# A change to a kernel

A Trainium2 kernel in raw Bass. Each change is traced through the code before it is run; then its result is given, and at the end why.

## The inputs

From the reference program:

~~~python
kernel_name = 'mk_lm_tower_d1_tok_ids768_r4_78cf5c'
~~~

The reference program's inputs, by name, type and shape:

~~~text
x: int32 [8, 512]
L0_tok_quantum_params: float32 [8000, 3, 6, 2]
L0_tok_post_w: float32 [192, 6]
L0_tok_post_b: float32 [192]
L0_attn_W_qkv: float32 [192, 576]
L0_attn_b_qkv: float32 [576]
L0_ffn_Wg: float32 [192, 8]
L0_ffn_W1: float32 [8, 192, 384]
L0_ffn_b1: float32 [8, 384]
L0_ffn_W2: float32 [8, 384, 192]
L0_ffn_b2: float32 [8, 192]
~~~

## The kernel

This version passes the check below. Parts that the changes do not touch are left out, as marked.

~~~python
import itertools
import math
from contextlib import ExitStack
import numpy as np
import concourse.bass as bass
from concourse import mybir
ALU = mybir.AluOpType
ACT = mybir.ActivationFunctionType
AX = mybir.AxisListType
F32 = mybir.dt.float32
I32 = mybir.dt.int32
U32 = mybir.dt.uint32
BF16 = mybir.dt.bfloat16
QUBITS = 6
LAYERS = 3
ANGLES = LAYERS * QUBITS * 2
EPS = 1e-5
ROUNDER = 1.5 * 2.0 ** 23
TWO_PI_HIGH = 6.28125
TWO_PI_LOW = 2 * math.pi - TWO_PI_HIGH
PI_BELOW = 3.1415925
CHUNK_BATCHES = (4, 4)
def build(nc, token_ids, angles, emb_two, emb_raw, qkv_w, gate_w, up_w, down_w, out):
    P = 128
    TOKENS = token_ids.shape[0] * token_ids.shape[1]
    BATCHES, SEQ = token_ids.shape
    D = qkv_w.shape[1] // 3
    D1 = D - P
    K1 = D1 + 1
    TILES = SEQ // P
    T = TOKENS // P
    E = gate_w.shape[1]
    HID = up_w.shape[1] // E
    HC = HID // P
    SCALE = 1.0 / math.sqrt(D)
    REGION = TOKENS + P
    STEP = 4
    BLOCKS = 2 * TOKENS // P + E - 1
    STEPS = -(-BLOCKS // STEP)
    ROWS = E * REGION + 2 * STEP * P
    RING = 4
    RESULTS = 8
    CHUNKS = len(CHUNK_BATCHES)
    LAST = [sum(CHUNK_BATCHES[:c + 1]) for c in range(CHUNKS)]
    TILE0 = [(LAST[c] - CHUNK_BATCHES[c]) * TILES for c in range(CHUNKS)]
    COUNT = [n * TILES for n in CHUNK_BATCHES]
    CT = max(COUNT)
    LATE = [LAST[c] - 2 for c in range(CHUNKS - 1)]
    ANGLE_TILES = (16, 11, 5)
    ANGLE_LAST = [sum(ANGLE_TILES[:p + 1]) for p in range(len(ANGLE_TILES))]
    ANGLE_CHUNK = (0, 1, 1)
    GATHERS_EARLY = 4
    FEATURE_BATCHES = (1, 3, 1, 3)
    FEATURE_LAST = [sum(FEATURE_BATCHES[:p + 1]) for p in range(len(FEATURE_BATCHES))]
    USED = ANGLES - QUBITS
    F = P // TILES
    PU = QUBITS + 1
    UNIT = 2 * QUBITS + 3
    GATE = UNIT + 1
    SHARE, DEST = UNIT + 1, UNIT + 2
    SHIFT = QUBITS + 2
    routed = nc.dram_tensor("routed", (ROWS, F), F32, kind="Internal").ap()
    ids_view = token_ids.rearrange("b (p j) -> p b j", j=TILES)
    out_rows = out.rearrange("b s d -> (b s) d")
    out_view = out.rearrange("b (p j) d -> b p (j d)", j=TILES)
    ctx = ExitStack()
    with ctx:
        def sb(name, shape, dt=F32):
            return ctx.enter_context(nc.sbuf_tensor(name, shape, dt))
        def sem(name):
            return ctx.enter_context(nc.semaphore(name))
        ids = sb("ids", [P, BATCHES, TILES], I32)
        theta_all = sb("theta_all", [P, T, ANGLES])
        angle_stages = sb("angle_stages", [P, 3, CT, ANGLES])
# ... lines 75 to 78 left out
        def table(name, *dims):
            return sb(name, [P, int(np.prod(dims)) * CT]), dims
# ... lines 81 to 109 left out
        before = sb("before", [P, P], BF16)
# ... lines 111 to 214 left out
        bank_a = ctx.enter_context(nc.psum_tensor("bank_a", [P, TILES, 512], F32))
        bank_b = ctx.enter_context(nc.psum_tensor("bank_b", [P, 2, 512], F32))
        bank_c = ctx.enter_context(nc.psum_tensor("bank_c", [P, 512], F32))
        bank_d = ctx.enter_context(nc.psum_tensor("bank_d", [P, 512], F32))
# ... lines 219 to 262 left out
        keys_done = sem("keys_done")
        keys_copied = sem("keys_copied")
        wt_done = sem("wt_done")
        wt_copied = sem("wt_copied")
# ... lines 267 to 269 left out
        queries_done = sem("queries_done")
        queries_copied = sem("queries_copied")
        st_done = sem("st_done")
        exp_done = sem("exp_done")
# ... lines 274 to 312 left out
        def blocks_of(s):
            return range(s * STEP, min(s * STEP + STEP, BLOCKS))
        def part_of(b):
            return [b < n for n in FEATURE_LAST].index(True)
        def part_tiles(p):
            c = [FEATURE_LAST[p] <= n for n in LAST].index(True)
            first = (FEATURE_LAST[p] - FEATURE_BATCHES[p]) * TILES
            return c, first, FEATURE_LAST[p] * TILES
        def angle_tiles(p):
            return ANGLE_CHUNK[p], ANGLE_LAST[p] - ANGLE_TILES[p], ANGLE_LAST[p]
        def of(entry, n):
            tensor, dims = entry
            names = "abcd"[0:len(dims)]
            return tensor[:, 0:int(np.prod(dims)) * n].rearrange(
                f"p ({' '.join(names)} t) -> p {' '.join(names)} t", **dict(zip(names, dims)))
# ... lines 328 to 379 left out
        def _(pool):
# ... lines 381 to 391 left out
            def gather_angles(first, last):
                for t in range(first, last):
                    b, j = divmod(t, TILES)
                    p = [t < n for n in ANGLE_LAST].index(True)
                    pool.indirect_dma_start(out=theta_all[:, t, :], out_offset=None, in_=angles,
                                            in_offset=bass.IndirectOffsetOnAxis(ids[:, b, j:j + 1], 0)
                                            ).then_inc(angles_in[p], 16)
# ... lines 399 to 402 left out
            def pstep(instruction):
                psteps[0] += 1
                instruction.then_inc(pair_step, 1)
            def pjoin():
                pool.wait_ge(pair_step, psteps[0])
# ... lines 408 to 431 left out
                pool.tensor_tensor(la[:, 2, :, 1], d2[:, 5:6].to_broadcast(two), r[:, 1, 0:3:2], ALU.mult)
                pool.tensor_tensor(lt[:, 0], lr[:, 0], r[:, 5, 2], ALU.mult)
                pool.tensor_tensor(lt[:, 1:6:4], lr[:, 4:6], r[:, 5, 2:3].to_broadcast(two), ALU.mult)
                pool.tensor_tensor(lt[:, 2:7:4], lr[:, 1:3], lv[:, 1:2].to_broadcast(two), ALU.mult)
                pool.tensor_tensor(lt[:, 3], lr[:, 3], lv[:, 1], ALU.mult)
                pstep(pool.tensor_tensor(lt[:, 7], lr[:, 6], lv[:, 0], ALU.mult))
                pjoin()
                pool.tensor_tensor(lt[:, 1], lr[:, 8], lt[:, 1], ALU.subtract)
                pool.tensor_tensor(lt[:, 5], lr[:, 7], lt[:, 5], ALU.add)
                pool.tensor_tensor(la[:, 1], la[:, 1], la[:, 2], ALU.add)
                pstep(pool.tensor_tensor(lcx[:, 0], r[:, 0, 0:4].rearrange("p (x z) t -> p x z t", x=2).unsqueeze(2).to_broadcast(
                    [P, 2, 2, 2, n]), la[:, 0].unsqueeze(3).to_broadcast([P, 2, 2, 2, n]), ALU.mult))
                pjoin()
                pool.tensor_tensor(lcx[:, 1, :, :, 0], r[:, 0, 1:6:4].unsqueeze(2).to_broadcast(four), la[:, 1], ALU.mult)
                pstep(pool.tensor_tensor(lcx[:, 1, :, :, 1], r[:, 0, 0:3:2].unsqueeze(2).to_broadcast(four), la[:, 1], ALU.mult))
                pjoin()
                pstep(pool.tensor_tensor(lc[:, 0], lc[:, 0], lc[:, 1], ALU.add))
                pjoin()
                pstep(pool.tensor_tensor(lc[:, 0], lc[:, 0], lt, ALU.mult))
                pjoin()
                pstep(pool.tensor_tensor(lc[:, 0, 0:4], lc[:, 0, 0:4], lc[:, 0, 4:8], ALU.add))
                pjoin()
                pstep(pool.tensor_tensor(lc[:, 0, 0:2], lc[:, 0, 0:2], lc[:, 0, 2:4], ALU.add))
                pjoin()
                pool.tensor_tensor(of(x_exp, n)[:, 5], lc[:, 0, 0], lc[:, 0, 1], ALU.add).then_inc(last_done, 1)
            def pair_strings(c):
                n = COUNT[c]
                r, t = of(bloch, n), of(turn, n)
                b, e, d2 = of(pair_b, n), of(pair_e, n), of(last_2, n)
                odd, tl = of(parity, n), of(tails, n)
                h, v = of(first_h, n), of(first_w, n)
                lr, lt, lv = of(last_r, n), of(last_t, n), of(last_v, n)
                la = of(last_a, n).rearrange("p k (x m) t -> p k x m t", x=2)
                lc = of(last_c, n)
                lcx = lc.rearrange("p k (x m z) t -> p k x m z t", x=2, m=2)
                s, d, x = of(pair_s, n), of(pair_d, n), of(x_exp, n)
                two, four = [P, 2, n], [P, 2, 2, n]
                pool.wait_ge(ring_ready, 1)
                pool.tensor_tensor(b[:, 3, :, 0], r[:, 0, 2:4], r[:, 1, 2:4], ALU.mult)
                pool.tensor_copy(b[:, 0:3, 0, 0], r[:, 3:6, 2])
                pool.tensor_tensor(odd[:, 1:5:3, 1], r[:, 0:3:2, 1], r[:, 1:4:2, 1], ALU.mult)
                pool.tensor_copy(odd[:, 0, 1], r[:, 0, 1])
                pool.tensor_tensor(h[:, 0:2], r[:, 1, 1:2].to_broadcast(two), r[:, 0, 2:4], ALU.mult)
                pool.tensor_tensor(h[:, 2:4], r[:, 1, 2:3].to_broadcast(two), r[:, 0, 1:4:2], ALU.mult)
                pool.tensor_tensor(e[:, 0, 0], r[:, 0, 2], r[:, 2, 2], ALU.mult)
                pool.tensor_tensor(e[:, 0, 5], r[:, 0, 3], r[:, 1, 3], ALU.mult)
                pool.tensor_tensor(e[:, 1:5, 6], r[:, 1:5, 1], r[:, 2:6, 2], ALU.mult)
                pool.tensor_copy(e[:, 1:5, 8], r[:, 2:6, 1])
                pool.tensor_tensor(lr.rearrange("p (a b) t -> p a b t", a=3),
                                         t[:, 5].unsqueeze(2).to_broadcast([P, 3, 3, n]),
                                         t[:, 0].unsqueeze(1).to_broadcast([P, 3, 3, n]), ALU.mult)
# ... lines 483 to 520 left out
                pjoin()
                pool.tensor_tensor(b[:, :, :, 1], r[:, 2:6, 1].unsqueeze(2).to_broadcast([P, 4, 2, n]), b[:, :, :, 0],
                                         ALU.mult)
                pool.tensor_tensor(e[:, 1:5, 6], e[:, 1:5, 6], b[:, :, 1, 0], ALU.mult)
                pool.tensor_tensor(lcx[:, 1, :, :, 0], r[:, 0, 1:6:4].unsqueeze(2).to_broadcast(four), la[:, 1], ALU.mult)
                pstep(pool.tensor_tensor(lcx[:, 1, :, :, 1], r[:, 0, 0:3:2].unsqueeze(2).to_broadcast(four), la[:, 1], ALU.mult))
                pjoin()
                for z in range(2):
                    pool.tensor_tensor(e[:, 1:5, 3 * z:3 * z + 3], r[:, 1:5, 2 + z].unsqueeze(2).to_broadcast(
                        [P, 4, 3, n]), b[:, :, z], ALU.mult)
                pstep(pool.tensor_tensor(lc[:, 0], lc[:, 0], lc[:, 1], ALU.add))
                pjoin()
                g = e.rearrange("p q (g b) t -> p q g b t", g=3)
                pool.tensor_tensor(g, g, t[:, 1:6].unsqueeze(2).to_broadcast([P, 5, 3, 3, n]), ALU.mult)
                pstep(pool.tensor_tensor(lc[:, 0], lc[:, 0], lt, ALU.mult))
                pjoin()
                pool.tensor_tensor(s, g[:, :, 0:2, 1], g[:, :, 0:2, 2], ALU.subtract)
                pool.tensor_tensor(d[:, :, 2], g[:, :, 2, 0], g[:, :, 2, 1], ALU.add)
                pstep(pool.tensor_tensor(lc[:, 0, 0:4], lc[:, 0, 0:4], lc[:, 0, 4:8], ALU.add))
                pjoin()
                pool.tensor_tensor(d[:, :, 0], g[:, :, 0, 0], s[:, :, 1], ALU.add)
                pool.tensor_tensor(d[:, :, 1], g[:, :, 1, 0], s[:, :, 0], ALU.subtract)
                pool.tensor_tensor(d[:, :, 2], d[:, :, 2], g[:, :, 2, 2], ALU.add)
                pstep(pool.tensor_tensor(lc[:, 0, 0:2], lc[:, 0, 0:2], lc[:, 0, 2:4], ALU.add))
                pjoin()
                pool.tensor_tensor(d, d, t[:, 0:5], ALU.mult)
                pstep(pool.tensor_tensor(x[:, 5], lc[:, 0, 0], lc[:, 0, 1], ALU.add))
                pjoin()
                pstep(pool.tensor_tensor(x[:, 0:5], d[:, :, 0], d[:, :, 1], ALU.add))
                pjoin()
                pstep(pool.tensor_tensor(x[:, 0:5], x[:, 0:5], d[:, :, 2], ALU.add))
                pjoin()
                pool.tensor_tensor(x, x, sin_of(c, 2, 0), ALU.mult).then_inc(pairs_done, 1)
            def rstd1(p):
                c, first, last = part_tiles(p)
                own = slice(first - TILE0[c], last - TILE0[c])
                pool.wait_ge(var1_done, c + 1)
                pool.tensor_tensor(rs1[:, own], ve1[:, own], minus_half[:, own], ALU.pow).then_inc(rs1_done, 1)
            def rstd2(b):
                pool.wait_ge(var2_done, b + 1)
                pool.tensor_tensor(rs2[:, :], ve2[:, :], minus_half[:, 0:TILES], ALU.pow).then_inc(rs2_done, 1)
            def scatter(b, k):
                pool.wait_ge(slot_done, b + 1)
                pool.wait_ge(gates_done, b + 1)
                hold(pool)
                for j in range(TILES):
                    pool.indirect_dma_start(
                        out=routed, out_offset=bass.IndirectOffsetOnAxis(slot[:, b, k, j:j + 1], 0),
                        in_=rows[:, b, k, j, :], in_offset=None).then_inc(scattered, 16)
            def constants():
                step(pool.iota(blk_i[:, :], [[1, BLOCKS]], base=0, channel_multiplier=0))
                step(pool.iota(exp_i[:, :], [[1, E]], base=0, channel_multiplier=0))
                pool.wait_ge(ones_done, 1)
                step(pool.affine_select(out=before_f[:, :], in_=ones[:, :], compare_op=ALU.is_gt, fill=0.0, base=0,
                                        pattern=[[1, P]], channel_multiplier=-1))
                pool.wait_ge(rows_clear, 1)
                step(pool.memset(rows[:, :, :, :, UNIT:UNIT + 1], 1.0))
                for k in range(2):
                    step(pool.iota(rows[:, :, k, :, DEST].bitcast(I32), [[SEQ, BATCHES], [1, TILES]], base=0,
                                   channel_multiplier=TILES))
                join()
                step(pool.tensor_copy(blk[:, :], blk_i[:, :]))
                step(pool.tensor_copy(exp_f[:, :], exp_i[:, :]))
                step(pool.tensor_copy(before[:, :], before_f[:, :]))
                join()
                pool.sem_inc(const_done, 1)
            gather_angles(COUNT[0], COUNT[0] + GATHERS_EARLY)
            join()
            constants()
            last_string(0)
            gather_angles(COUNT[0] + GATHERS_EARLY, ANGLE_LAST[1])
            rstd1(0)
            rstd1(1)
            gather_angles(ANGLE_LAST[1], T)
            pair_strings(1)
            rstd2(0)
            pool.wait_ge(pads_out, 16 * (E + 1))
            for b in range(BATCHES):
                scatter(b, 0)
                if b == 0:
                    rstd1(2)
                    rstd1(3)
                if b + 1 < BATCHES:
                    rstd2(b + 1)
                scatter(b, 1)
            pool.wait_ge(h2_out, 16 * BATCHES)
            pool.wait_ge(order_done, 1)
            for m in range(BLOCKS):
                last_shared = pool.value_load(t_i[0:1, 1, m:m + 1], min_val=1, max_val=BLOCKS + 1)
                pool.wait_ge(y_done, m + 1)
                pool.wait_ge(landed, last_shared)
                hold(pool)
                pool.indirect_dma_start(
                    out=out_rows, out_offset=bass.IndirectOffsetOnAxis(
                        xb[:, m // STEP % RING, m % STEP, DEST:DEST + 1].bitcast(I32), 0),
                    in_=y[:, m % RESULTS, :], in_offset=None, bounds_check=TOKENS - 1,
                    oob_is_err=False, compute_op=ALU.add).then_inc(added[m % RESULTS], 16)
        @block.vector
        def _(dve):
            steps = [0]
            def step(instruction):
# ... lines 622 to 659 left out
            def reduce_angles(p):
                c, first, last = angle_tiles(p)
                theta = theta_all[:, first:last, 0:USED]
                count, near, fold = [a[:, first - TILE0[c]:last - TILE0[c], 0:USED] for a in (turns, turned, folded)]
                dve.wait_ge(angles_in[p], 16 * (last - first))
                cstep(dve.tensor_scalar(count, theta, 1 / (2 * math.pi), ROUNDER, ALU.mult, ALU.add))
                cjoin()
                cstep(dve.tensor_scalar(count, count, ROUNDER, None, ALU.subtract))
                cjoin()
                cstep(dve.scalar_tensor_tensor(theta, count, -TWO_PI_HIGH, theta, ALU.mult, ALU.add))
                cjoin()
                cstep(dve.scalar_tensor_tensor(theta, count, -TWO_PI_LOW, theta, ALU.mult, ALU.add))
                cjoin()
                dve.tensor_scalar(near, theta, PI_BELOW, -PI_BELOW, ALU.min, ALU.max).then_inc(reduced, 1)
                dve.wait_ge(reduced, p + 1)
                dve.scalar_tensor_tensor(fold, near, -1.0, near, ALU.mult, ALU.max).then_inc(folded_done, 1)
# ... lines 676 to 680 left out
            def rotations(c):
                n = COUNT[c]
                r, t = of(bloch, n), of(turn, n)
                both_rows = [P, QUBITS, 2, n]
                if c > 0 and n != COUNT[c - 1]:
                    set_constants(n)
                dve.wait_ge(trig_done, 2 * len([p for p in ANGLE_CHUNK if p <= c]))
# ... lines 688 to 866 left out
            def chain_link(c, k):
                cjoin()
                chain_products(c, k)
                cjoin()
                chain_sum(c, k)
# ... lines 872 to 896 left out
            def both_ends(c):
                n = COUNT[c]
                cjoin()
                dve.wait_ge(pairs_done, 1)
                dve.tensor_tensor(ev[:, TILE0[c]:TILE0[c] + n, 0:QUBITS].rearrange("p t q -> p q t"), of(z_exp, n),
                                  of(x_exp, n), ALU.subtract).then_inc(ev_done, 1)
# ... lines 903 to 966 left out
            def variance1(c):
# ... lines 968 to 977 left out
                form(c, 0, E)
            def features(p):
                c, first, last = part_tiles(p)
                n = last - first
                tiles = slice(first, last)
                own = slice(first - TILE0[c], last - TILE0[c])
                scale = rs1[:, own].unsqueeze(2)
                dve.wait_ge(rs1_done, p + 1)
                dve.tensor_tensor(u[:, tiles, 0:PU], ev[:, tiles, 0:PU], scale.to_broadcast([P, n, PU]), ALU.mult
                                  ).then_inc(u_done, 1)
                step(dve.tensor_tensor(form_s[:, own, 0], form_s[:, own, 0], scale.to_broadcast([P, n, E]), ALU.mult))
                join()
                dve.tensor_tensor(w[:, tiles, 0:E], form_s[:, own, 0], form_w[:, 0, :, PU].unsqueeze(1).to_broadcast([P, n, E]),
                                  ALU.add).then_inc(w_done, 1)
            def row_max(b, h):
                dve.wait_ge(s_done, 2 * b + h + 1)
                dve.tensor_reduce(nmax[:, b % 2, 2 * h:2 * h + 2], bank_a[:, 0:2, :], AX.X, ALU.max, negate=True
                                  ).then_inc(max_done, 1)
            def spread_max(b):
                dve.wait_ge(max_done, 2 * b + 2)
                if b >= 2:
                    dve.wait_ge(queries_done, b - 1)
                dve.tensor_copy(w_rep[:, b % 2, :, :, SHIFT],
                                nmax[:, b % 2, :].unsqueeze(2).to_broadcast([P, TILES, TILES])).then_inc(w_rep_done, 1)
            def context(b):
                dve.wait_ge(pv_done, b + 1)
                pu = bank_c[:, 0:P].rearrange("p (j f) -> p j f", f=F)[:, :, 0:E]
                step(dve.reciprocal(rinv[:, :], pu[:, :, PU]))
                join()
                dve.tensor_tensor(ev[:, b * TILES:(b + 1) * TILES, PU:UNIT], pu,
                                  rinv[:, :].unsqueeze(2).to_broadcast([P, TILES, E]), ALU.mult).then_inc(pu_done, 1)
            def shares(b):
                dve.wait_ge(gap_exp, b + 1)
                step(dve.tensor_scalar(gap_1[:, :], gap_e[:, :], 1.0, None, ALU.add))
                join()
                step(dve.reciprocal(rows[:, b, 0, :, SHARE], gap_1[:, :]))
                join()
                step(dve.tensor_tensor(rows[:, b, 1, :, SHARE], rows[:, b, 0, :, SHARE], gap_e[:, :], ALU.mult))
                join()
                step(dve.tensor_tensor(shared[:, :, :, :], mask[:, b % 2],
                                       rows[:, b, :, :, SHARE:SHARE + 1].to_broadcast([P, 2, TILES, E]), ALU.mult))
                join()
                dve.tensor_tensor(ev[:, b * TILES:(b + 1) * TILES, GATE:GATE + E], shared[:, 0], shared[:, 1], ALU.add
                                  ).then_inc(gates_done, 1)
            def slots(b):
                dve.wait_ge(rank_done, b + 1)
                rank = bank_c[:, P:P + TILES * E].rearrange("p (j e) -> p j e", e=E)
                dve.tensor_tensor(slot_e[:, :, :, :], mask[:, b % 2],
                                  rank.unsqueeze(1).to_broadcast([P, 2, TILES, E]), ALU.mult).then_inc(rank_read, 1)
                dve.wait_ge(rank_read, b + 1)
                step(dve.tensor_reduce(slot_r[:, :, :], slot_e[:, :, :, :], AX.X, ALU.add))
                join()
                dve.scalar_tensor_tensor(slot[:, b], choice[:, b % 2], float(REGION), slot_r[:, :, :],
                                         ALU.mult, ALU.add).then_inc(slot_done, 1)
# ... lines 1032 to 1042 left out
            def route(b):
# ... lines 1044 to 1053 left out
                step(dve.tensor_tensor(
                    mask[:, b % 2], choice[:, b % 2].unsqueeze(3).to_broadcast([P, 2, TILES, E]),
                    exp_f[:, :].unsqueeze(1).unsqueeze(1).to_broadcast([P, 2, TILES, E]), ALU.is_equal))
                join()
                step(dve.tensor_tensor(both[:, b, 0:TILES, :], mask[:, b % 2, 0], mask[:, b % 2, 1], ALU.add))
                join()
                with nc.allow_low_precision(reason="whole numbers up to 32 are exact in bfloat16"):
                    dve.tensor_reduce(both[:, b + 1, TILES, :], both[:, b].rearrange("p j e -> p e j"), AX.X, ALU.add
                                      ).then_inc(mask_done, 1)
            def normed(b):
                dve.wait_ge(rs2_done, b + 1)
                dve.tensor_tensor(gap_2[:, :], gap[:, :], rs2[:, :], ALU.mult).then_inc(gap_done, 1)
                step(dve.tensor_tensor(
                    rows[:, b, :, :, 0:UNIT], ev[:, b * TILES:(b + 1) * TILES, 0:UNIT].unsqueeze(1).to_broadcast(
                        [P, 2, TILES, UNIT]),
                    rs2[:, :].unsqueeze(1).unsqueeze(3).to_broadcast([P, 2, TILES, UNIT]), ALU.mult))
            for part in circuit_parts[1:5]:
                part(0)
            expectations(0)
            weights()
            variance1(0)
            features(0)
            features(1)
            reduce_angles(1)
            for i in range(-2, BATCHES + 2):
                late = i in LATE
                if i == 2:
                    dve.wait_ge(const_done, 1)
                if i >= 2:
                    variance2(i - 2)
                    route(i - 2)
                if i - 1 in LATE:
                    row_max(i + 1, 0)
                    features(3)
                if 1 <= i <= BATCHES:
                    context(i - 1)
                if 0 <= i + 1 < BATCHES:
                    row_max(i + 1, 1)
                    spread_max(i + 1)
                if i == 0:
                    rotations(1)
                    chain_start(1)
                if i == 1:
                    chain_link(1, 3)
                    chain_link(1, 4)
                if i == 2:
                    normed(0)
                if i >= 2:
                    slots(i - 2)
                if i == 2:
                    shares(0)
                if i + 2 < BATCHES and not late:
                    row_max(i + 2, 0)
                if i == -1:
                    reduce_angles(2)
                if i == 0:
                    chain_link(1, 1)
                    chain_link(1, 2)
                if i == 1:
                    chain_ends(1)
                if late:
                    both_ends(1)
                    variance1(1)
                    features(2)
                if i > 2:
                    normed(i - 2)
                    shares(i - 2)
            dve.wait_ge(count_done, 1)
            step(dve.tensor_scalar(count_i[:, 0:2], bank_a[:, 0, 0:2 * E].rearrange("p (h e) -> p h e", h=2), float(P - 1),
                                   None, ALU.add))
            step(dve.tensor_copy(count_i[:, 2], bank_a[:, 0, E:2 * E]))
            join()
            step(dve.tensor_scalar(nblk_i[:, :, :], count_i[:, :, :], 7, None, ALU.arith_shift_right))
            join()
            step(dve.tensor_copy(nblk[:, :, :], nblk_i[:, :, :]))
            step(dve.tensor_copy(cum[:, 0, :], nblk_i[:, 0, :]))
            join()
            step(dve.tensor_scalar(skip[:, :], nblk[:, 0, :], -float(P), float(REGION), ALU.mult, ALU.add))
            c = 0
            for shift in (1, 2, 4):
                step(dve.tensor_copy(cum[:, 1 - c, 0:shift], cum[:, c, 0:shift]))
                step(dve.tensor_tensor(cum[:, 1 - c, shift:E], cum[:, c, shift:E], cum[:, c, 0:E - shift], ALU.add))
                join()
                c = 1 - c
            step(dve.tensor_tensor(ge[:, :, :], blk[:, :].unsqueeze(1).to_broadcast([P, E, BLOCKS]),
                                   cum[:, c, :].unsqueeze(2).to_broadcast([P, E, BLOCKS]), ALU.is_ge))
            step(dve.tensor_tensor(first_late[:, :], cum[:, c, 0:E - 1], nblk[:, 2, 1:E], ALU.add))
            join()
            past = ge[:, 0:E - 1, :]
            step(dve.tensor_reduce(t_exp[:, :], past.rearrange("p e m -> p m e"), AX.X, ALU.add))
# ... lines 1144 to 1196 left out
            for m in range(BLOCKS):
                weighted(m)
                if m % STEP == 1 and m // STEP + 2 < STEPS:
                    expert_of(m // STEP + 2)
        @block.scalar
        def _(act):
            def trig(p):
                c, first, last = angle_tiles(p)
                own = slice(first - TILE0[c], last - TILE0[c])
                act.wait_ge(reduced, p + 1)
                act.activation(sine[:, c % 2, :, own], turned[:, own, 0:USED].rearrange("p t f -> p f t"), ACT.Sin
                               ).then_inc(trig_done, 1)
                act.wait_ge(folded_done, p + 1)
                act.activation(cosine[:, c % 2, :, own], folded[:, own, 0:USED].rearrange("p t f -> p f t"), ACT.Sin,
                               bias=half_pi[:, 0:1], scale=-1.0).then_inc(trig_done, 1)
            def up_copy():
                act.wait_ge(up_done, 1)
                act.copy(up_all[:, :], bank_a[:, 0, 0:HID]).then_inc(up_copied, 1)
            def keys_copy(b):
                act.wait_ge(keys_done, b + 1)
                act.copy(keys_t[:, b % 3, :], bank_d[:, :]).then_inc(keys_copied, 1)
            def wt_copy(b):
                act.wait_ge(wt_done, b + 1)
                act.copy(wt[:, b % 2, :], bank_a[:, 3, 0:P]).then_inc(wt_copied, 1)
            def queries_copy(b):
                act.wait_ge(queries_done, b + 1)
                act.copy(queries_t[:, :], bank_d[:, :]).then_inc(queries_copied, 1)
            def at_copy(b):
                act.wait_ge(at_done, b + 1)
                act.copy(at[:, :], bank_a[:, 2, 0:P]).then_inc(at_copied, 1)
            def a2t_copy(b):
                act.wait_ge(a2t_done, b + 1)
                act.copy(a2t[:, :], bank_a[:, 3, 0:P]).then_inc(a2t_copied, 1)
            def softmax(b, h):
                act.wait_ge(st_done, 2 * b + h + 1)
                if b > 0:
                    act.wait_ge(context_done, b)
                act.activation(prob[:, 2 * h:2 * h + 2, :], bank_b[:, :, :], ACT.Exp).then_inc(exp_done, 1)
            def context_copy(b):
                act.wait_ge(context_done, b + 1)
                act.copy(context_t[:, :], bank_c[:, 0:P]).then_inc(context_copied, 1)
            def h2_copy(b, h):
                act.wait_ge(h2_done, 2 * b + h + 1)
                act.copy(hres[:, b, 2 * h * D:2 * (h + 1) * D].rearrange("p (n d) -> p n d", n=2),
                         bank_a[:, 2:4, 0:D]).then_inc(h2_copied, 1)
            def spread_u(b):
                act.wait_ge(u_done, part_of(b) + 1)
                if b >= 2:
                    act.wait_ge(keys_done, b - 1)
                act.copy(u_rep[:, b % 2, :, :, 0:SHIFT + 1],
                         u[:, b * TILES:(b + 1) * TILES, 0:SHIFT + 1].unsqueeze(2).to_broadcast(
                             [P, TILES, TILES, SHIFT + 1])).then_inc(u_spread, 1)
            def spread_w(b):
                act.wait_ge(w_done, part_of(b) + 1)
                if b >= 2:
                    act.wait_ge(queries_done, b - 1)
                act.copy(w_rep[:, b % 2, :, :, 0:E],
                         w[:, b * TILES:(b + 1) * TILES, 0:E].unsqueeze(2).to_broadcast([P, TILES, TILES, E])
                         ).then_inc(w_spread, 1)
            def gap_exponent(b):
                act.wait_ge(gap_done, b + 1)
                if b > 0:
                    act.wait_ge(gates_done, b)
                act.activation(gap_e[:, :], gap_2[:, :], ACT.Exp).then_inc(gap_exp, 1)
            act.wait_ge(dve_step, 1)
            act.activation(gelu_ahead[:, :], half_pi[:, 0:1], ACT.Sin)
            trig(0)
            up_copy()
            spread_u(0)
            for i in range(-2, BATCHES + 4):
                late = i in LATE
                if 0 <= i < BATCHES:
                    queries_copy(i)
                if 1 <= i <= BATCHES:
                    context_copy(i - 1)
                if 4 <= i:
                    h2_copy(i - 4, 0)
                if -2 < i < BATCHES - 2 and not late:
                    spread_u(i + 2)
                if 0 <= i + 1 < BATCHES:
                    spread_w(i + 1)
                if i == 0:
                    trig(2)
                if 0 <= i < BATCHES:
                    softmax(i, 0)
                if 4 <= i:
                    h2_copy(i - 4, 1)
                if i + 2 < BATCHES and not late:
                    wt_copy(i + 2)
                    keys_copy(i + 2)
                if i == -2:
                    trig(1)
                if 1 <= i <= BATCHES:
                    at_copy(i - 1)
                if i == 2:
                    gap_exponent(0)
                if 0 <= i < BATCHES:
                    softmax(i, 1)
                if 2 < i < BATCHES + 2:
                    gap_exponent(i - 2)
                if 3 <= i < BATCHES + 3:
                    a2t_copy(i - 3)
                if late:
                    wt_copy(i + 2)
                    spread_u(i + 2)
                    keys_copy(i + 2)
            act.activation(gelu_ahead[:, :], half_pi[:, 0:1], ACT.Gelu)
            def gelu(m):
                s, n = divmod(m, STEP)
                act.wait_ge(hid_done, s + 1)
                if m >= STEP:
                    act.wait_ge(y_mm, m - STEP + 1)
                act.activation(hid[:, n, :], bank_a[:, n, 0:HID], ACT.Gelu).then_inc(gelu_done, 1)
            def xt_copy(s):
                act.wait_ge(xt_done, s + 1)
                if s > 0:
                    act.wait_ge(hid_done, s)
                act.copy(xt[:, 0, :], bank_d[:, 0:P]).then_inc(xt_copied, 1)
            def up_now_copy(s):
                act.wait_ge(picked, s + 1)
                if s >= 2:
                    act.wait_ge(hid_done, s - 1)
                act.copy(up_now[:, s % 2, :], bank_c[:, 0:HID]).then_inc(up_now_copied, 1)
            act.wait_ge(table_done, 1)
            first_rows = [act.value_load(t_i[0:1, 0, m:m + 1], min_val=0, max_val=ROWS - P)
                          for m in range(1, STEP, 2)]
            up_now_copy(0)
            act.wait_ge(scattered, 16 * 2 * T)
            for m, row in zip(range(1, STEP, 2), first_rows):
                act.dma_start(xb[:, 0, m, :], routed[bass.ds(row, P), :]).then_inc(block_in[0], 16)
            up_now_copy(1)
            xt_copy(0)
            for m in range(BLOCKS):
                s, n = divmod(m, STEP)
                gelu(m)
                if n == 1 and s + 1 < STEPS:
                    xt_copy(s + 1)
                if n == STEP - 1 and s + 2 < STEPS:
                    up_now_copy(s + 2)
        @block.tensor
        def _(pe):
# ... lines 1338 to 1352 left out
            pe.matmul(bank_a[:, 3, 0:E], lt1[0:D1, 0, :], lt1[0:D1, 0, 0:E], start=False, stop=True
                      ).then_inc(lifted_done, 1)
            pe.wait_ge(lifted_copied, 1)
            pe.matmul(bank_b[:, 0, 0:P], lqk0[:, 0, :], lqk0[:, 1, :], start=True, stop=False)
            pe.matmul(bank_b[:, 0, 0:P], lqk1[:, 0, :], lqk1[:, 1, :], start=False, stop=True).then_inc(score_done, 1)
            pe.wait_ge(m2_centered, 1)
            pe.transpose(bank_c[:, 0:P], m2c[:, 0:P], ident[:, :])
            pe.transpose(bank_c[0:K1, P:2 * P], m2c[:, P:D + 1], ident[:, :]).then_inc(m2t_done, 1)
            pe.wait_ge(m2t_copied, 1)
            pe.matmul(bank_d[:, 0:GATE], mt0[:, :], mt0[:, 0:GATE], start=True, stop=False)
            pe.matmul(bank_d[:, 0:GATE], mt1[0:D1, :], mt1[0:D1, 0:GATE], start=False, stop=True)
            pe.matmul(bank_d[:, GATE:GATE + E], mt0[:, :], wg0[:, :], start=True, stop=False)
            pe.matmul(bank_d[:, GATE:GATE + E], mt1[0:D1, :], wg1[:, :], start=False, stop=True).then_inc(gram_done, 1)
            pe.wait_ge(score_spread, 2)
            pe.wait_ge(ones_done, 1)
            pe.matmul(bank_b[:, 1, 0:2 * E * E], ones[0:F, :], form_d[:, :, :, :].rearrange("p a b f -> p (a b f)"), start=True, stop=True).then_inc(score_rep, 1)
            pe.wait_ge(up_in, 32)
            for e in range(E):
                pe.matmul(bank_a[:, 0, 0:HID], spread0[:, e, :], up0[:, e, :], start=(e == 0), stop=False)
                mm = pe.matmul(bank_a[:, 0, 0:HID], spread1[:, e, :], up1[0:K1, e, :], start=False, stop=(e == E - 1))
            mm.then_inc(up_done, 1)
            def flat(tensor, b):
                return tensor[:, b * TILES:(b + 1) * TILES, :].rearrange("p j f -> p (j f)")
            def keys(b):
                pe.wait_ge(u_spread, b + 1)
                if b == 1:
                    pe.wait_ge(keys_copied, 1)
                if b >= 2:
                    pe.wait_ge(queries_copied, b - 1)
                for j in range(TILES):
                    mm = pe.transpose(bank_d[:, j * P:(j + 1) * P],
                                      u_rep[:, b % 2, j, :, :].rearrange("p g f -> p (g f)"), ident[:, :])
                mm.then_inc(keys_done, 1)
            def factor(b):
                pe.wait_ge(w_done, part_of(b) + 1)
                if b > 0:
                    pe.wait_ge(wt_copied, b)
                if b >= 6:
                    pe.wait_ge(h2_copied, 2 * (b - 5))
                pe.transpose(bank_a[:, 3, 0:P], flat(w, b), ident[:, :]).then_inc(wt_done, 1)
            def queries(b):
                pe.wait_ge(w_spread, b + 1)
                pe.wait_ge(w_rep_done, b + 1)
                pe.wait_ge(keys_copied, min(b + 2, BATCHES))
                for j in range(TILES):
                    mm = pe.transpose(bank_d[:, j * P:(j + 1) * P],
                                      w_rep[:, b % 2, j, :, :].rearrange("p g f -> p (g f)"), ident[:, :])
                mm.then_inc(queries_done, 1)
            def both_scores(bt, bs, h):
                if 0 <= bt < BATCHES:
                    pe.wait_ge(queries_copied, bt + 1)
                    if 2 * bt + h > 0:
                        pe.wait_ge(exp_done, 2 * bt + h)
                if 0 <= bs < BATCHES:
                    pe.wait_ge(keys_copied, bs + 1)
                    pe.wait_ge(wt_copied, bs + 1)
                    if bs == 0:
                        pe.wait_ge(up_copied, 1)
                    if 2 * bs + 1 - h > 0:
                        pe.wait_ge(max_done, 2 * bs + 1 - h)
                for n in range(2):
                    if 0 <= bt < BATCHES:
                        k = 2 * h + n
                        r = slice(k * F, (k + 1) * F)
                        mm = pe.matmul(bank_b[:, n, :], keys_t[r, bt % 3, k * P:(k + 1) * P], queries_t[r, :],
                                       start=True, stop=True)
                        if n == 1:
                            mm.then_inc(st_done, 1)
                    if 0 <= bs < BATCHES:
                        j = 2 * (1 - h) + n
                        r = slice(j * F, (j + 1) * F)
                        mm = pe.matmul(bank_a[:, n, :], wt[r, bs % 2, :], keys_t[r, bs % 3, :], start=True, stop=True)
                        if n == 1:
                            mm.then_inc(s_done, 1)
            def context(b):
                pe.wait_ge(exp_done, 2 * b + 2)
                if b > 0:
                    pe.wait_ge(pu_done, b)
                if b >= 2:
                    pe.wait_ge(rank_read, b - 1)
                for k in range(TILES):
                    for j in range(TILES):
                        mm = pe.matmul(bank_c[j * F:(j + 1) * F, 0:P], u[:, b * TILES + k, :],
                                       prob[:, k, j * P:(j + 1) * P], start=(k == 0), stop=(k == TILES - 1),
                                       skip_group_check=True)
                mm.then_inc(context_done, 1)
            def merged(b):
                pe.wait_ge(context_copied, b + 1)
                pe.transpose(bank_c[:, 0:P], context_t[:, :], ident[:, :]).then_inc(pv_done, 1)
            def a_transpose(b):
                pe.wait_ge(pu_done, b + 1)
                if b > 0:
                    pe.wait_ge(t2_copied, b)
                if b >= 3:
                    pe.wait_ge(h2_copied, 2 * (b - 2))
                pe.transpose(bank_a[:, 2, 0:P], flat(ev, b), ident[:, :]).then_inc(at_done, 1)
            def gram(b):
                pe.wait_ge(at_copied, b + 1)
                pe.matmul(bank_a[:, 2, 2 * P:2 * P + TILES * (GATE + E)], at[:, :],
                          var2_w[:, :, :].rearrange("p j f -> p (j f)"), start=True, stop=True).then_inc(t2_done, 1)
            def ranks(b):
                pe.wait_ge(const_done, 1)
                pe.wait_ge(mask_done, b + 1)
                pe.wait_ge(t2_copied, b + 1)
                pe.wait_ge(pu_done, min(b + 2, BATCHES))
                at_col = P
                pe.matmul(bank_c[:, at_col:at_col + TILES * E], before[:, :],
                          both[:, b, 0:TILES, :].rearrange("p j e -> p (j e)"), start=True, stop=False, skip_group_check=True)
                pe.matmul(bank_c[:, at_col:at_col + TILES * E], ones_b[:, :],
                          both[:, b, TILES:TILES + 1, :].to_broadcast([P, TILES, E]), start=False, stop=False,
                          skip_group_check=True)
                for j in range(1, TILES):
                    mm = pe.matmul(bank_c[:, at_col + j * E:at_col + TILES * E], ones_b[:, :],
                                   both[:, b, 0:TILES - j, :].rearrange("p j e -> p (j e)"), start=False,
                                   stop=(j == TILES - 1), skip_group_check=True)
                mm.then_inc(rank_done, 1)
            def a2_transpose(b):
                pe.wait_ge(gates_done, b + 1)
                pe.wait_ge(wt_copied, min(b + 6, BATCHES))
                if b > 0:
                    pe.wait_ge(h2_copied, 2 * b)
                pe.transpose(bank_a[:, 3, 0:P], flat(ev, b), ident[:, :]).then_inc(a2t_done, 1)
            def residual(b, h):
                pe.wait_ge(a2t_copied, b + 1)
                pe.wait_ge(t2_copied, min(b + 3, BATCHES))
                pe.wait_ge(wt_copied, min(b + 6, BATCHES))
                if 2 * b + h > 0:
                    pe.wait_ge(h2_copied, 2 * b + h)
                for n in range(2):
                    r = slice((2 * h + n) * F, (2 * h + n + 1) * F)
                    mm = pe.matmul(bank_a[:, 2 + n, 0:D], a2t[r, :], m2[r, :], start=True, stop=True)
                mm.then_inc(h2_done, 1)
            pe.wait_ge(weights_done, 3)
            for i in range(-2, BATCHES + 4):
                late = i in LATE
                if 0 <= i < BATCHES:
                    queries(i)
                if 1 <= i <= BATCHES:
                    context(i - 1)
                if 4 <= i:
                    residual(i - 4, 0)
                both_scores(i, i + 1, 0)
                if 4 <= i:
                    residual(i - 4, 1)
                if 1 <= i <= BATCHES:
                    merged(i - 1)
                if i + 2 < BATCHES and not late:
                    factor(i + 2)
                    keys(i + 2)
                if 1 <= i <= BATCHES:
                    a_transpose(i - 1)
                if 2 <= i < BATCHES + 2:
                    ranks(i - 2)
                both_scores(i, BATCHES if late else i + 2, 1)
                if 1 <= i <= BATCHES:
                    gram(i - 1)
                if 3 <= i < BATCHES + 3:
                    a2_transpose(i - 3)
                if late:
                    factor(i + 2)
                    keys(i + 2)
                    both_scores(BATCHES, i + 2, 1)
            pe.matmul(bank_a[:, 0, 0:E], ones_b[:, :], both[:, BATCHES, TILES, :], start=True, stop=True)
            pe.matmul(bank_a[:, 0, E:2 * E], ones_b[:, :], both[:, BATCHES // 2, TILES, :], start=True, stop=True
                      ).then_inc(count_done, 1)
            def block_transpose(s):
                pe.wait_ge(block_in[s % RING], 16 * (STEP * (s // RING) + len(blocks_of(s))))
                if s > 0:
                    pe.wait_ge(xt_copied, s)
                pe.transpose(bank_d[:, 0:P], xb[:, s % RING, :, :].rearrange("p n f -> p (n f)"), ident[:, :]
                             ).then_inc(xt_done, 1)
            def pick_up(s):
                pe.wait_ge(pick_done, s + 1)
                if s > 0:
                    pe.wait_ge(up_now_copied, s)
                pe.matmul(bank_c[:, 0:HID], pick[:, s % 2].rearrange("p n f -> p (n f)"), up_all[:, :],
                          start=True, stop=True).then_inc(picked, 1)
            def up_proj(s):
                pe.wait_ge(xt_copied, s + 1)
                if s > 0:
                    pe.wait_ge(gelu_done, s * STEP)
                pe.wait_ge(up_now_copied, s + 1)
                for c in range(HC):
                    for n in range(len(blocks_of(s))):
                        r = slice(n * F, (n + 1) * F)
                        mm = pe.matmul(bank_a[:, n, c * P:(c + 1) * P], up_now[r, s % 2, c * P:(c + 1) * P], xt[r, 0, :],
                                       start=True, stop=True)
                mm.then_inc(hid_done, 1)
# ... lines 1541 to 1558 left out
            for m in range(BLOCKS):
                s, n = divmod(m, STEP)
                down_proj(m)
                if n == 0 and s + 1 < STEPS:
                    block_transpose(s + 1)
                if n == 1 and s + 1 < STEPS:
                    up_proj(s + 1)
                if n == 2 and s + 2 < STEPS:
                    pick_up(s + 2)
def kernel(x, L0_tok_quantum_params, L0_tok_post_w, L0_tok_post_b, L0_attn_W_qkv, L0_attn_b_qkv, L0_ffn_Wg,
# ... lines 1569 to 1603 left out
    for name in arrays:
        arrays[name] = np.ascontiguousarray(arrays[name])
        aps.append(nc.dram_tensor(name, arrays[name].shape, mybir.dt.from_np(arrays[name].dtype),
                                  kind="ExternalInput").ap())
    out = nc.dram_tensor("out", (x.shape[0], x.shape[1], embed), F32, kind="ExternalOutput").ap()
# ... lines 1609 to 1612 left out
~~~

## The check

Each version is built for the chip and then run in the instruction-level simulator with its race detector on. The run must end, and the outputs must be finite and agree with the reference within bounds. A version can fail by a data race, a semaphore race, a deadlock, NaN or inf, wrong values, a read of memory that it has not written, or a refusal by the build. The simulator fills memory that was never written with NaN and refuses most reads of bytes that still belong to an earlier tile. The race detector takes semaphore waits and drains, with what follows from them, as order. Queue order serves between TensorE's matmuls and transposes, except in the row-tile case below; on another engine it does not order a compute instruction's write after an earlier compute instruction's read, whatever the distance. It also counts as data races, when nothing orders them, two engines on one PSUM bank and 32-partition quadrant, reads included; two matmuls from different row tiles of one tiling mode into one bank and quadrant; and two Pool instructions in which different Q7 cores both read or both write the same 16 partitions, the cores being counted from each operand's start partition. A wait on an engine's compute instruction covers its earlier compute instructions. Most reads of SBUF or PSUM bytes last written under another tensor's name are refused, padding included.

## Change 1, to the kernel above

~~~diff
--- before.py
+++ after.py
@@ -46,6 +46,7 @@
     COUNT = [n * TILES for n in CHUNK_BATCHES]
     CT = max(COUNT)
     LATE = [LAST[c] - 2 for c in range(CHUNKS - 1)]
+    CHUNK_START = LAST[0:CHUNKS - 1]
     ANGLE_TILES = (16, 11, 5)
     ANGLE_LAST = [sum(ANGLE_TILES[:p + 1]) for p in range(len(ANGLE_TILES))]
     ANGLE_CHUNK = (0, 1, 1)
@@ -454,7 +455,7 @@
                 pstep(pool.tensor_tensor(lc[:, 0, 0:2], lc[:, 0, 0:2], lc[:, 0, 2:4], ALU.add))
                 pjoin()
                 pool.tensor_tensor(of(x_exp, n)[:, 5], lc[:, 0, 0], lc[:, 0, 1], ALU.add).then_inc(last_done, 1)
-            def pair_strings(c):
+            def pair_strings(c, between):
                 n = COUNT[c]
                 r, t = of(bloch, n), of(turn, n)
                 b, e, d2 = of(pair_b, n), of(pair_e, n), of(last_2, n)
@@ -543,6 +544,7 @@
                 pool.tensor_tensor(d[:, :, 2], d[:, :, 2], g[:, :, 2, 2], ALU.add)
                 pstep(pool.tensor_tensor(lc[:, 0, 0:2], lc[:, 0, 0:2], lc[:, 0, 2:4], ALU.add))
                 pjoin()
+                between()
                 pool.tensor_tensor(d, d, t[:, 0:5], ALU.mult)
                 pstep(pool.tensor_tensor(x[:, 5], lc[:, 0, 0], lc[:, 0, 1], ALU.add))
                 pjoin()
@@ -592,8 +594,7 @@
             rstd1(0)
             rstd1(1)
             gather_angles(ANGLE_LAST[1], T)
-            pair_strings(1)
-            rstd2(0)
+            pair_strings(1, lambda: rstd2(0))
             pool.wait_ge(pads_out, 16 * (E + 1))
             for b in range(BATCHES):
                 scatter(b, 0)
@@ -1076,18 +1077,21 @@
             features(1)
             reduce_angles(1)
             for i in range(-2, BATCHES + 2):
-                late = i in LATE
+                seam, after = i in LATE, i - 1 in LATE
                 if i == 2:
                     dve.wait_ge(const_done, 1)
                 if i >= 2:
                     variance2(i - 2)
                     route(i - 2)
-                if i - 1 in LATE:
-                    row_max(i + 1, 0)
-                    features(3)
+                if after:
+                    features(2)
                 if 1 <= i <= BATCHES:
                     context(i - 1)
-                if 0 <= i + 1 < BATCHES:
+                if i == 2 or after:
+                    normed(i - 2)
+                if after:
+                    features(3)
+                if 0 <= i + 1 < BATCHES and not after:
                     row_max(i + 1, 1)
                     spread_max(i + 1)
                 if i == 0:
@@ -1096,13 +1100,11 @@
                 if i == 1:
                     chain_link(1, 3)
                     chain_link(1, 4)
-                if i == 2:
-                    normed(0)
                 if i >= 2:
                     slots(i - 2)
-                if i == 2:
-                    shares(0)
-                if i + 2 < BATCHES and not late:
+                if i == 2 or after:
+                    shares(i - 2)
+                if i + 2 < BATCHES and not seam and not after:
                     row_max(i + 2, 0)
                 if i == -1:
                     reduce_angles(2)
@@ -1111,11 +1113,15 @@
                     chain_link(1, 2)
                 if i == 1:
                     chain_ends(1)
-                if late:
+                if seam:
                     both_ends(1)
                     variance1(1)
-                    features(2)
-                if i > 2:
+                if after:
+                    row_max(i + 1, 0)
+                    row_max(i + 1, 1)
+                    spread_max(i + 1)
+                    row_max(i + 2, 0)
+                if i > 2 and not after:
                     normed(i - 2)
                     shares(i - 2)
             dve.wait_ge(count_done, 1)
@@ -1264,16 +1270,16 @@
             up_copy()
             spread_u(0)
             for i in range(-2, BATCHES + 4):
-                late = i in LATE
+                seam, after = i in LATE, i - 1 in LATE
                 if 0 <= i < BATCHES:
                     queries_copy(i)
                 if 1 <= i <= BATCHES:
                     context_copy(i - 1)
                 if 4 <= i:
                     h2_copy(i - 4, 0)
-                if -2 < i < BATCHES - 2 and not late:
+                if -2 < i < BATCHES - 2 and not seam and not after:
                     spread_u(i + 2)
-                if 0 <= i + 1 < BATCHES:
+                if 0 <= i + 1 < BATCHES and not after:
                     spread_w(i + 1)
                 if i == 0:
                     trig(2)
@@ -1281,7 +1287,7 @@
                     softmax(i, 0)
                 if 4 <= i:
                     h2_copy(i - 4, 1)
-                if i + 2 < BATCHES and not late:
+                if i + 2 < BATCHES and not seam and not after:
                     wt_copy(i + 2)
                     keys_copy(i + 2)
                 if i == -2:
@@ -1294,12 +1300,15 @@
                     softmax(i, 1)
                 if 2 < i < BATCHES + 2:
                     gap_exponent(i - 2)
+                if after:
+                    for b in (i + 1, i + 2):
+                        spread_u(b)
+                        wt_copy(b)
+                        keys_copy(b)
+                        if b == i + 1:
+                            spread_w(b)
                 if 3 <= i < BATCHES + 3:
                     a2t_copy(i - 3)
-                if late:
-                    wt_copy(i + 2)
-                    spread_u(i + 2)
-                    keys_copy(i + 2)
             act.activation(gelu_ahead[:, :], half_pi[:, 0:1], ACT.Gelu)
             def gelu(m):
                 s, n = divmod(m, STEP)
@@ -1375,10 +1384,10 @@
                 return tensor[:, b * TILES:(b + 1) * TILES, :].rearrange("p j f -> p (j f)")
             def keys(b):
                 pe.wait_ge(u_spread, b + 1)
-                if b == 1:
-                    pe.wait_ge(keys_copied, 1)
+                if b == 1 or b - 1 in CHUNK_START:
+                    pe.wait_ge(keys_copied, b)
                 if b >= 2:
-                    pe.wait_ge(queries_copied, b - 1)
+                    pe.wait_ge(queries_copied, b if b in CHUNK_START else b - 1)
                 for j in range(TILES):
                     mm = pe.transpose(bank_d[:, j * P:(j + 1) * P],
                                       u_rep[:, b % 2, j, :, :].rearrange("p g f -> p (g f)"), ident[:, :])
@@ -1393,7 +1402,10 @@
             def queries(b):
                 pe.wait_ge(w_spread, b + 1)
                 pe.wait_ge(w_rep_done, b + 1)
-                pe.wait_ge(keys_copied, min(b + 2, BATCHES))
+                if b + 1 in CHUNK_START:
+                    pe.wait_ge(queries_copied, b)
+                else:
+                    pe.wait_ge(keys_copied, min(b + 2, BATCHES))
                 for j in range(TILES):
                     mm = pe.transpose(bank_d[:, j * P:(j + 1) * P],
                                       w_rep[:, b % 2, j, :, :].rearrange("p g f -> p (g f)"), ident[:, :])
@@ -1484,34 +1496,38 @@
                 mm.then_inc(h2_done, 1)
             pe.wait_ge(weights_done, 3)
             for i in range(-2, BATCHES + 4):
-                late = i in LATE
+                seam, after = i in LATE, i - 1 in LATE
                 if 0 <= i < BATCHES:
                     queries(i)
                 if 1 <= i <= BATCHES:
                     context(i - 1)
                 if 4 <= i:
                     residual(i - 4, 0)
-                both_scores(i, i + 1, 0)
+                both_scores(i, BATCHES if after else i + 1, 0)
                 if 4 <= i:
                     residual(i - 4, 1)
                 if 1 <= i <= BATCHES:
                     merged(i - 1)
-                if i + 2 < BATCHES and not late:
+                if i + 2 < BATCHES and not seam and not after:
                     factor(i + 2)
                     keys(i + 2)
                 if 1 <= i <= BATCHES:
                     a_transpose(i - 1)
                 if 2 <= i < BATCHES + 2:
                     ranks(i - 2)
-                both_scores(i, BATCHES if late else i + 2, 1)
+                both_scores(i, BATCHES if seam or after else i + 2, 1)
                 if 1 <= i <= BATCHES:
                     gram(i - 1)
-                if 3 <= i < BATCHES + 3:
-                    a2_transpose(i - 3)
-                if late:
+                if after:
+                    factor(i + 1)
+                    keys(i + 1)
+                    both_scores(BATCHES, i + 1, 1)
+                    both_scores(BATCHES, i + 1, 0)
                     factor(i + 2)
                     keys(i + 2)
                     both_scores(BATCHES, i + 2, 1)
+                if 3 <= i < BATCHES + 3:
+                    a2_transpose(i - 3)
             pe.matmul(bank_a[:, 0, 0:E], ones_b[:, :], both[:, BATCHES, TILES, :], start=True, stop=True)
             pe.matmul(bank_a[:, 0, E:2 * E], ones_b[:, :], both[:, BATCHES // 2, TILES, :], start=True, stop=True
                       ).then_inc(count_done, 1)
~~~

### Trace

1. Hunks in order.
 - `CHUNK_START = LAST[0:CHUNKS - 1]`: new Python list.
 - `pair_strings(c, between)`: `between()` runs after a `pjoin()`, before `d *= t`. The caller passes `rstd2(0)`, which touches `rs2`, `ve2`, `var2_done`, `rs2_done`.
 - Vector loop: `features(2)`, `features(3)`, `normed`, `shares` and the `row_max`/`spread_max` of batches 4 and 5 move (`u`, `w`, `form_s`, `gap_2`, `rows`, `nmax`, `w_rep`, bank_a 0-1).
 - Scalar loop: `spread_u`, `wt_copy`, `keys_copy`, `spread_w` of batches 4 and 5 move to the end of one trip.
 - `keys`/`queries`: changed waits over bank_d.
 - Tensor loop: `factor`, `keys`, `both_scores` of batches 4 and 5 move; `a2_transpose` goes after them.

2. Constants. `CHUNK_BATCHES=(4,4)` gives LAST=[4,8], LATE=[2], CHUNK_START=[4], BATCHES=8. T=32 (angle tiles 16+11+5), so TILES=4 and F=32. `seam` is i=2, `after` is i=3. FEATURE_LAST=[1,4,5,8], so batch 4 is part 2 and batches 5 to 7 are part 3. No use of the old name `late` survives in the three loops: each printed use is replaced or deleted.

3. Are the counters still fed in batch order?
 - `row_max`: (0,0) at -2; (0,1),(1,0) at -1; (1,1),(2,0) at 0; (2,1),(3,0) at 1; (3,1) at 2; (4,0),(4,1),(5,0) at 3; (5,1),(6,0) at 4; (6,1),(7,0) at 5; (7,1) at 6. In order.
 - `spread_u`: 0 ahead, 1,2,3 at -1,0,1, none at 2, 4 and 5 at 3, 6 at 4, 7 at 5.
 - `spread_w`: 3 at 2, 4 at 3, 5 at 4.
 - Scores: `both_scores(2,3,0)` ends batch 3 (`s_done` 8); trip 3 gives (4,h=1), (4,h=0), (5,h=1), raising it to 9, 10, 11; `both_scores(4,5,0)` gives 12. The h=1 call uses j=0,1, the half that `row_max(b,0)` takes. Halves agree.

4. Can bank_d be overwritten before its copy? Its writers in order are queries(2), queries(3), keys(4), keys(5), queries(4), keys(6).
 - queries(3): 3+1 is in CHUNK_START, so it waits `queries_copied >= 3`, the copy of queries(2).
 - keys(4): `b in CHUNK_START`, so `queries_copied >= 4`, the copy of queries(3).
 - keys(5): 4 is in CHUNK_START, so `keys_copied >= 5`, the copy of keys(4).
 - queries(4): `keys_copied >= 6`. keys(6): `queries_copied >= 5`.
 Each wait names the immediately preceding tenant, so the bank is guarded at every handover.

5. Are the SBUF rings safe?
 - `keys_copy(4)` writes keys_t[1] and `keys_copy(5)` keys_t[2]; the last readers are batches 1 and 2. Scalar has passed `softmax(3,1)`, hence `st_done >= 8`, and matmuls complete in program order (the Trainium skill's TensorE page), so those reads are over.
 - wt[0] for batch 4 and wt[1] for 5: `wt_done` of a transpose issued after the score matmuls of batches 2 and 3 covers them. wt[0] for batch 6 follows factor(6), after batch 4's scores.
 - u_rep[0], u_rep[1]: `keys_done >= 3` and `>= 4`. w_rep[0]: `queries_done >= 3` on both writers, whose columns differ (0:E against SHIFT).
 - nmax[0] was read by spread_max(2); queries(2) waited for `w_rep_done >= 3` before later scores raise `s_done` to 9. nmax[1] closes the same way through queries(3) and `w_rep_done >= 4`.

6. Bank_a. Banks 0-1: score (4,1) waits `max_done >= 8`, (4,0) waits 9, (5,1) waits 10, then `both_scores(4,5,0)` waits 11. Successive h values use different row tiles into one bank (rows 0 then 64 for bank 0), but the intervening wait on Vector's reading orders them. Bank 3: factor(4) needs `wt_copied >= 4`, factor(5) needs 5, a2_transpose(0) needs `min(6, 8)` = 6. Scalar runs `wt_copy(5)` before `a2t_copy(0)`, matching the Tensor order. The dropped `both_scores(3,4,0)` leaves only the batch 3 scores into bank_b, with `exp_done` waits 6 and 7.

7. Does trip 3 deadlock?
 - Vector: variance2(1) and route(1), partly left out, keep their place; then features(2) needs `rs1_done >= 3`. Pool gives it after scatter(0,0), which needs `slots(0)` and `shares(0)` from trip 2, and `var1_done >= 2` from variance1(1), trip 2.
 - context(2) needs merged(2): queries(3) needs `w_spread` 4 and `w_rep_done` 4, both from trip 2; both_scores(3,8,0) needs `queries_copied` 4 and `exp_done` 6. Met.
 - normed(1) needs `rs2_done >= 2`; Pool reaches rstd2(1) after rstd1(2) and rstd1(3), and `var2_done` 2 is already given.
 - slots(1) needs ranks(1), which needs `mask_done` 2 and `pu_done` 3: both earlier on Vector.
 - shares(1) needs gap_exponent(1), after softmax(3,1), so both_scores(3,8,1) with `exp_done` 7. No step of this waits on a later Vector row_max.
 - Scalar's block: spread_u(4) (`u_done` 3), wt_copy(4) (factor(4), `w_done` 3), keys_copy(4), spread_w(4), spread_u(5) (`u_done` 4, features(3) issued earlier). wt_copy(5) waits factor(5), behind score (4,0), which waits row_max(4,0); Vector reaches it after shares(1). Then row_max(5,0) pairs with score (5,1). No cycle.
 - Trip 4: queries(4) needs `w_rep_done` 5, `w_spread` 5; residual(0,0) needs `a2t_copied` 1, `t2_copied` 3. All feeders precede or sit in Vector's or Scalar's own trip 4, unblocked.

8. Does `between` close a circle? Pool stops in pair_strings at `var2_done >= 1`; Vector raises it in variance2(0), start of trip 2. `both_ends(1)`, which waits `pairs_done`, comes at the end of trip 2. normed(0), now after context(1), needs only `rs2_done` 1. Pool waits in lines 483 to 520 are left out, but rstd2(0) formerly came after all of them, so the move only relaxes. The inserted `pow` writes `rs2`, which no pair op touches; `psteps` is unchanged.

9. Do moved Vector writes lose an intervening wait over an earlier read?
 - gap_2 in normed(1): shares(0) waited `gap_exp` 1 in trip 2.
 - `gap` read by normed: printed joins in route's tail and in context come after route's writes.
 - `gap` rewritten in trip 4: shares(1) waited `gap_exp` 2, which follows `gap_done` 2.
 - rs2 rewritten by rstd2(2): it waits `var2_done` 3, raised after normed(1) and the joins in shares(1).
 - slot_r, shared, gap_1, rinv: each has a `join()` between the last read and the next write, since shares(0) and shares(1) both join.
 - rows of batch 1: normed(1) still precedes shares(1), whose `gates_done` the scatter waits for.

10. Weighing. No fault was found. The riskiest new access is keys(4) transposing into bank_d straight behind queries(3); `queries_copied` with `b if b in CHUNK_START` closes it, and `keys_copied >= b` closes keys(5). The forecast is a pass; the remaining doubt lies in left-out bodies such as variance2 and route.

Verdict before the run: it passes the check (chance of passing: 88 in 100).

### Result

The version passed the check. It also gave the right result on a Trainium2 chip.

## Why change 1 passed

A near version deadlocked:

~~~text
DeadlockException: Deadlock detected!
simulate(): machine quiescent with 31 timeline(s) still parked — deadlock:
  core 0 I-1494: parked on SemWait { wait: SyncWait { sync_type: semaphore, id: 165, ant_name: Some("var2_done"), wait_mode: sem_ge_imm, wait_value: Some(3), wait_reg: None }, receive_overhead_ns: 35 }
  core 0 I-3223: parked on SemWait { wait: SyncWait { sync_type: semaphore, id: 150, ant_name: Some("s_done"), wait_mode: sem_ge_imm, wait_value: Some(11), wait_reg: None }, receive_overhead_ns: 7 }
[cut]
~~~

From that version to this one:

~~~diff
--- before.py
+++ after.py
@@ -1385,8 +1385,8 @@
             def keys(b):
                 pe.wait_ge(u_spread, b + 1)
-                if b == 1 or b - 2 in CHUNK_START:
+                if b == 1 or b - 1 in CHUNK_START:
                     pe.wait_ge(keys_copied, b)
                 if b >= 2:
-                    pe.wait_ge(queries_copied, b if b - 1 in CHUNK_START else b - 1)
+                    pe.wait_ge(queries_copied, b if b in CHUNK_START else b - 1)
                 for j in range(TILES):
                     mm = pe.transpose(bank_d[:, j * P:(j + 1) * P],
~~~

The easiest place to break was the wait in `keys(5)`. Trip `i = 3` issues it on TensorE, while `queries(4)` comes on the same queue in trip 4. So `keys(5)` may ask for at most `queries_copied >= 4`, the copies of `queries(0)` to `queries(3)`.

The line `b if b in CHUNK_START else b - 1`, with `CHUNK_START = [4]`, gives exactly 4. `b - 1 in CHUNK_START` adds `keys_copied >= 5`, the true previous tenant of bank_d.

The near version's `b if b - 1 in CHUNK_START` made `keys(5)` wait for 5, a copy of the later `queries(4)`. TensorE stops there, so score (5, h = 1) never raises `s_done` to 11. The parked wait on 11 is likely `row_max(5, 0)`. Vector then never reaches `variance2(2)`, and Pool's `var2_done` wait for 3 is likely `rstd2(2)`. The part of the message shown prints neither function name nor the TensorE wait.

The rule comes from the code: a queue's wait must not need an increment that hangs on a later instruction of that queue. Bank_d was already ordered here: `both_scores(3, BATCHES, 0)` waits `queries_copied >= 4` before `keys(4)`, and `both_scores(BATCHES, 4, 1)` waits `keys_copied >= 5` before `keys(5)`.

The trace in hindsight. The forecast was right. Step 4 decided it, with step 7. Step 4 gave `keys(5)` its `keys_copied >= 5` but did not count its `queries_copied` wait, which is 4. Step 7's "No cycle" therefore skipped the very count on which the near version hung.

Step 8 is false in "the move only relaxes": the move also puts `var2_done >= 1` ahead of the `d` product, and so ahead of `pairs_done`. The step's own earlier lines show that this closes.

Step 1 is too broad where it moves `spread_max` and `spread_w` of batch 5: `spread_max(5)` and `spread_w(5)` stay in trip 4, as step 3 counts for `spread_w`. Nothing later rests on it.

Steps 7 to 9 rested partly on left-out bodies (`variance2`, `route`, pair lines). The simulator pass settles those doubts for the simulator only; the chip run shows a right result there.

To carry over. When tenants of one PSUM bank are reissued in a new order across a seam, count each wait's value at every seam index, and check both that it covers the previous tenant's copy and that no later instruction of the same queue must supply it.
